# A change to a kernel

A Trainium2 kernel in raw Bass. Each change is traced through the code before it is run; then its result is given, and at the end why.

## The inputs

From the reference program:

~~~python
kernel_name = 'mk_xattn_ffn_d1_seqx_r8_42ee46'
~~~

The reference program's inputs, by name, type and shape:

~~~text
x: float32 [16, 100, 256]
ctx_2048: float32 [16, 1444, 256]
L0_xattn_Wq: float32 [256, 256]
L0_xattn_bq: float32 [256]
L0_xattn_Wkv: float32 [256, 512]
L0_xattn_bkv: float32 [512]
L0_xattn_Wp: float32 [256, 256]
L0_xattn_bp: float32 [256]
L0_ffn_Wr: float32 [256, 8]
L0_ffn_br: float32 [8]
L0_ffn_W1: float32 [256, 1024]
L0_ffn_b1: float32 [1024]
L0_ffn_W2: float32 [1024, 256]
L0_ffn_b2: float32 [256]
L0_ffn_A1: float32 [8, 16, 256]
L0_ffn_B1: float32 [8, 1024, 16]
L0_ffn_A2: float32 [8, 16, 1024]
L0_ffn_B2: float32 [8, 256, 16]
~~~

## The kernel

This version passes the check below. Parts that the changes do not touch are left out, as marked.

~~~python
from contextlib import ExitStack
import concourse.bass as bass
import numpy as np
from concourse import mybir
F32 = mybir.dt.float32
BF16 = mybir.dt.bfloat16
F16 = mybir.dt.float16
ALU = mybir.AluOpType
ACT = mybir.ActivationFunctionType
AX = mybir.AxisListType
RMAX = bass.bass_isa.ReduceOp.max
ds = bass.ds
P = 128
BATCH, SEQ, D = 16, 100, 256
H, HD = 16, 16
NQ = BATCH * SEQ
NK = 16 * 1444
E, R, FF = 8, 16, 1024
DC = D // P
FC = FF // P
LORA_SCALE = 2.0
EPS = 1e-5
QMAX = 127.0
PMAX = 255.0
SMIN = 1e-8
RNE = 12582912.0
INT_STEP = 2.0 ** -24
QT_TILES = 13
NQP = QT_TILES * P
XTILES = 16
TPS = 4
STEP = TPS * P
Q_STEPS = XTILES // TPS
K_STEPS = NK // STEP
STEPS = Q_STEPS + K_STEPS + 1
RING = 3
LOOP_AT = Q_STEPS + 1
LOOP_N = (STEPS - 1 - RING - LOOP_AT) // RING
BODIES = 12
CHUNKS = 2 * BODIES
CSTEP = 962
CSIZE = NK - (CHUNKS - 1) * CSTEP
CHALF = CSIZE // 2
JOBS = 2 * QT_TILES
BLOCKS, BODY_C = 4, 3
QB = NQ // BLOCKS
GROUPS, GT = 15, 4
BTILES = GROUPS * GT
TILES = BODY_C * BTILES + 1
LASTK = NK - P
DUP = BODY_C * BTILES * P - LASTK
YR = 5
LAG_SUM, LAG_PV = 1, 2
S2_RING = 3
SINGLE = (2, 6, 10, 14)
JOBS_AT = [1 if s in SINGLE else 2 for s in range(GROUPS)]
REGION = BTILES * P
REGIONS = [(0, REGION), (REGION, REGION), (2 * REGION, NK - 2 * REGION)]
KROWS = ((0, 0), (16, 0), (32, 0), (48, 1), (64, 1), (80, 2))
QROWS = ((0, 0), (16, 1), (32, 2), (48, 0), (64, 1), (80, 0))
NROW = 6 * HD
MROW = NROW + 3
SROWS = (0, 16, 32, 64, 80, 96)
HALVES = ((0, 48), (64, 112))
QS_PARTS = ((0, 7), (7, QT_TILES))
VCH = 20
VPARTS = GROUPS // 5
SLOTS_BLOCK = BODY_C * JOBS + 2
SLOTS_HEAD = BLOCKS * SLOTS_BLOCK + 2
assert sum(JOBS_AT) == JOBS and CSIZE % 2 == 0 and DUP == 64
assert Q_STEPS + 1 + RING * LOOP_N <= STEPS - 2
EPI_SLOT = 6
ITEMS = FC * E
BATCH_I = 8
AR, CR = 4, 16
R_STEPS = 8 + 2 * 9 + 1
class Step:
    def __init__(self, first, i=None):
        self.first, self.i = first, i
        self.n = first if i is None else first + RING * i
        self.r = first % RING
    def uses(self, since):
        u = (self.first - since) // RING + 1
        return u if self.i is None else u + self.i
    def __add__(self, k):
        return Step(self.first + k, self.i)
def prep_slots(eng, slot):
    for k in range(-1, LOOP_AT):
        slot(Step(k))
    with eng.Fori(0, LOOP_N) as i:
        for s in range(RING):
            slot(Step(LOOP_AT + s, i))
    for k in range(LOOP_AT + RING * LOOP_N, STEPS + 1):
        slot(Step(k))
def has(k, first=0):
    return k.i is not None or first <= k.first < STEPS
def build(nc, x, ctx, Wq, bq, Wkv, bkv, Wp, bp, Wr, br, W1, b1, W2, b2, A1, B1, A2, B2, out):
    stack = ExitStack()
    with stack:
        def sem(name):
            return stack.enter_context(nc.semaphore(name))
        def dram(name, shape, dt):
            return nc.dram_tensor(name, shape, dt, kind="Internal").ap()
        def tensors(st):
            return lambda name, shape, dt: st.enter_context(nc.sbuf_tensor(name, shape, dt))
# ... lines 106 to 112 left out
        psum = stack.enter_context(nc.psum_tensor("psum", [P, 8, 512], F32))
        sb = tensors(stack)
# ... lines 115 to 126 left out
        O = sb("O", [SEQ, BLOCKS * H + 1, BLOCKS, HD], F32)
# ... lines 128 to 145 left out
        with ExitStack() as st:
            sb = tensors(st)
            K3 = sb("K3", [P, 2, NK], BF16)
            QT = sb("QT", [P, 3, NQP], BF16)
            QS = sb("QS", [P, NQP], BF16)
# ... lines 151 to 154 left out
            mT = sb("mT", [3 * QT_TILES, P], BF16)
            vwin = sb("vwin", [P, VPARTS, VCH, HD], F16)
            vxw = sb("vxw", [P, HD], F16)
            acc_s = sb("acc_s", [P, QB], F32)
            rsum = sb("rsum", [SEQ, BLOCKS], F32)
            with ExitStack() as st2:
                sb = tensors(st2)
                y = sb("y", [P, YR, GT, QB], F32)
                yx = sb("yx", [P, QB], F32)
                xh = sb("xh", [P, YR, GT, QB], F16)
                xhx = sb("xhx", [P, QB], F16)
            with ExitStack() as st2:
                sb = tensors(st2)
                vin = sb("vin", [P, VCH, D], F32)
                vo = sb("vo", [P, H, VCH, HD], F16)
                vinx = sb("vinx", [P, D], F32)
                vox = sb("vox", [P, H, HD], F16)
        with ExitStack() as st:
            sb = tensors(st)
            x1 = sb("x1", [SEQ, BATCH, D], F32)
            wp = sb("wp", [P, DC, D], F32)
            bp_r = sb("bp_r", [SEQ, D], F32)
            st2n = sb("st2n", [SEQ, 3, BATCH], F32)
            hT = sb("hT", [P, DC, NQ], F32)
            wr = sb("wr", [P, DC, E], F32)
            br_r = sb("br_r", [SEQ, E], F32)
            lg = sb("lg", [SEQ, 4, BATCH, E], F32)
            lgs = sb("lgs", [SEQ, 2, BATCH], F32)
            iota_e = sb("iota_e", [SEQ, E], F32)
            combT = sb("combT", [E, NQ], F32)
            combS = sb("combS", [E, QB], F32)
            sel_e = sb("sel_e", [E, E, P], F32)
            combB = sb("combB", [P, E, QB], F32)
            w1 = sb("w1", [P, DC, FF], F32)
            w2 = sb("w2", [P, FC, D], F32)
            b1c = sb("b1c", [P, FC], F32)
            b2_r = sb("b2_r", [E, D], F32)
            a1T = sb("a1T", [P, DC, P], F32)
            b1T = sb("b1T", [R * E, FF], F32)
            a2T = sb("a2T", [P, FC, P], F32)
            b2x = sb("b2x", [P, 2, D], F32)
            mask_d = sb("mask_d", [P, E], F32)
            t1d = sb("t1d", [P, E, QB], F32)
            mix = sb("mix", [P, FC, QB], F32)
            t2s = sb("t2s", [P, 2, QB], F32)
            res = sb("res", [SEQ, BLOCKS, D], F32)
            iota_i = sb("iota_i", [SEQ, E], mybir.dt.int32)
            with ExitStack() as st2:
                sb = tensors(st2)
                attn = sb("attn", [SEQ, BATCH, D], F32)
                sq2 = sb("sq2", [SEQ, BATCH, D], F32)
                oT = sb("oT", [P, DC, QB], F32)
                a1 = sb("a1", [P, D], F32)
                a2 = sb("a2", [P, FF], F32)
                b1n = sb("b1n", [P, FC, E, R], F32)
                b2n = sb("b2n", [P, DC, 2, 4, 32], F32)
            with ExitStack() as st2:
                sb = tensors(st2)
                act_a = sb("act_a", [P, AR, QB], F32)
                act_c = sb("act_c", [P, CR, QB], F32)
        pool_passed, sp_passed, pe_passed = sem("pool_passed"), sem("sp_passed"), sem("pe_passed")
        weights_in, x_in, ident_ready, zeroed = sem("weights_in"), sem("x_in"), sem("ident_ready"), sem("zeroed")
# ... lines 217 to 232 left out
        k1_in, qs_in = [sem(f"k1_in{j}") for j in range(2)], [sem(f"qs_in{j}") for j in range(2)]
        k_in = [sem(f"k_in{r}") for r in range(3)]
        q_in, m_in = sem("q_in"), sem("m_in")
        v_in = [sem(f"v_in{q}") for q in range(VPARTS)]
        vxw_in = sem("vxw_in")
        main_init, ones_ready, ring_init = sem("main_init"), sem("ones_ready"), sem("ring_init")
        s1_ready, s1_free = sem("s1_ready"), sem("s1_free")
        m_step, m3_ready, mt_copied = sem("m_step"), sem("m3_ready"), sem("mt_copied")
        s2_ready, exp_done = sem("s2_ready"), sem("exp_done")
        summed, summed_x = sem("summed"), sem("summed_x")
        rounded_y, rounded_yx = sem("rounded_y"), sem("rounded_yx")
        table_ready = sem("table_ready")
        pv_done, pv_done_x = sem("pv_done"), sem("pv_done_x")
        evicted, rsum_done = sem("evicted"), sem("rsum_done")
        fw_in, x1_in, out_stored = sem("fw_in"), sem("x1_in"), sem("out_stored")
        b2n_zero, f_const, f_zero = sem("b2n_zero"), sem("f_const"), sem("f_zero")
        w_turned, w_ready, attn_ready = sem("w_turned"), sem("w_ready"), sem("attn_ready")
        o_turned, oT_ready, o_proj, x1_ready = sem("o_turned"), sem("oT_ready"), sem("o_proj"), sem("x1_ready")
        ln2_step, ln2_root, h_turned, hT_ready = sem("ln2_step"), sem("ln2_root"), sem("h_turned"), sem("hT_ready")
        logits, r_step, r_exp, comb_ready = sem("logits"), sem("r_step"), sem("r_exp"), sem("comb_ready")
        comb_turned, combT_ready, comb_spread = sem("comb_turned"), sem("combT_ready"), sem("comb_spread")
# ... lines 254 to 256 left out
        def wait_prep_stores(eng):
            for r in range(RING):
                last = Step(STEPS - 1 - (STEPS - 1 - r) % RING)
                eng.wait_ge(k_stored[r], 48 * last.uses(r))
                eng.wait_ge(v_stored[r], 16 * last.uses(Q_STEPS + (r - Q_STEPS) % RING))
        def kv_psum(j):
            return psum[:, 2 + j, :]
        ct_psum, kt_psum = psum[:, 0:2, :], psum[:, 6:8, :]
        def qi_psum(c):
            return psum[:, 2 * c:2 * c + 2, :].rearrange("p a n -> p (a n)").bitcast(BF16)
        def s1_buf(n):
            return psum[:, 2 * (n % 2):2 * (n % 2) + 2, :]
        def s2_bank(j):
            return psum[:, 4 + j % S2_RING, 0:QB]
        ACC = psum[:, 7, 0:QB]
        def block_of(h, b):
            return BLOCKS * h + b
        def groups_before(h, b, c):
            return BODY_C * GROUPS * block_of(h, b) + GROUPS * c
        def tiles_before(h, b, c):
            return TILES * block_of(h, b) + 1 + BTILES * c
        def body_of(h, b, c):
            return BODIES * h + BODY_C * b + c
        PRO_SLOTS = BODIES * JOBS + 2
        def s1_at(h, b, c, pass1):
            if pass1:
                return PRO_SLOTS + SLOTS_HEAD * h + SLOTS_BLOCK * b + JOBS * c
            return PRO_SLOTS + SLOTS_HEAD * (H - 1) + 2 * b
        def bodies(eng, body, head_start=lambda h, pass1: None):
            with eng.Fori(0, H - 1) as h:
                head_start(h, True)
                with eng.Fori(0, BLOCKS) as b:
                    body(h, b, 0, True)
                    with eng.Fori(1, BODY_C) as c:
                        body(h, b, c, True, later=True)
                body(h, None, None, True)
            head_start(H - 1, False)
            with eng.Fori(0, BLOCKS) as b:
                body(H - 1, b, 0, False)
                with eng.Fori(1, BODY_C) as c:
                    body(H - 1, b, c, False, later=True)
        FW = 16 * (10 + E + E * DC)
        T2 = psum[:, 4:6, 0:QB]
        def item(i):
            pair, e, f2 = i // (2 * E), i % (2 * E) // 2, i % 2
            return 2 * pair + f2, e, 2 * (pair % 2) + f2
        def pool_after(pool):
            pool.wait_ge(s1_free, 2 + s1_at(H - 1, BLOCKS, 0, False) + 2)
            pool.memset(b2n[:], 0.0).then_inc(b2n_zero, 1)
            pool.iota(iota_i[:], pattern=[[1, E]], base=0, channel_multiplier=0).then_inc(f_const, 1)
            pool.memset(sel_e[:], 0.0).then_inc(f_zero, 1)
            pool.memset(mask_d[:], 0.0).then_inc(f_zero, 1)
            pool.wait_ge(f_zero, 2)
            pool.affine_select(out=sel_e[:], in_=sel_e[:], compare_op=ALU.not_equal, fill=1.0, base=0,
                               pattern=[[-1, E], [0, P]], channel_multiplier=1).then_inc(f_const, 1)
            seen = 2
            for step, value in ((0, 1.0), (1, -1.0)):
                for r in range(R):
                    m = mask_d[:, step:E]
                    pool.affine_select(out=m, in_=m, compare_op=ALU.not_equal, fill=value, base=-r,
                                       pattern=[[-R, E - step]], channel_multiplier=1).then_inc(f_zero, 1)
                    seen += 1
                    pool.wait_ge(f_zero, seen)
            pool.sem_inc(f_const, 1)
            with pool.Fori(0, BLOCKS) as b:
                for i in range(ITEMS):
                    f, e, _ = item(i)
                    pool.wait_ge(c_made, AR + ITEMS * b + i + 1)
                    if e == 0:
                        if i < 2:
                            pool.wait_ge(block_done, b)
                        pool.sem_inc(pool_passed, 1)
                        pool.tensor_scalar(mix[:, f, :], act_c[:, i % CR, :], 1.0, 0.0, ALU.mult, ALU.add)\
                            .then_inc(mixed, 1)
                    else:
                        pool.wait_ge(mixed, CR + ITEMS * b + i - 1)
                        pool.tensor_tensor(mix[:, f, :], mix[:, f, :], act_c[:, i % CR, :], ALU.add).then_inc(mixed, 1)
        def act_after(act):
# ... lines 335 to 351 left out
            act.activation(combT[:].rearrange("p (b n) -> p b n", b=BLOCKS), psum[0:E, 0:4, 0:QB], ACT.Copy)\
                .then_inc(combT_ready, 1)
            with act.Fori(0, BLOCKS) as b:
                for e in range(E):
                    act.wait_ge(comb_spread, E * b + e + 1)
# ... lines 357 to 359 left out
                for i in range(ITEMS):
                    f, e, bank = item(i)
                    act.wait_ge(p_ready, ITEMS * b + i + 1)
                    act.wait_ge(c_made, ITEMS * b + i + 1)
                    act.activation(act_a[:, i % AR, :], psum[:, bank, 0:QB], ACT.Gelu_apprx_tanh, bias=b1c[:, f:f + 1])\
                        .then_inc(a_ready, 1)
                act.wait_ge(t2_done_c, CR // BATCH_I + (ITEMS // BATCH_I) * (b + 1))
                act.wait_ge(block_done, b)
                act.activation(t2s[:], T2, ACT.Copy).then_inc(t2_copied, 1)
        def dve_after(dve):
            dve.wait_ge(x1_in, 16)
            dve.wait_ge(fw_in, FW)
            rows = O[:, 1:, :, :].rearrange("p (h b) s d -> p (b s) h d", h=H)
            for hh in range(H):
                last = dve.tensor_tensor(attn[:, :, hh * HD:(hh + 1) * HD], rows[:, :, hh, :],
                                         vscale[0:SEQ, hh * HD:(hh + 1) * HD].unsqueeze(1).to_broadcast([SEQ, BATCH, HD]),
                                         ALU.mult)
            last.then_inc(attn_ready, 1)
            dve.tensor_tensor(x1[:], x1[:], bp_r[:].unsqueeze(1).to_broadcast([SEQ, BATCH, D]), ALU.add)\
                .then_inc(ln2_step, 1)
            dve.wait_ge(ln2_step, 1)
# ... lines 381 to 385 left out
            for b in range(BLOCKS):
                dve.wait_ge(o_proj, b + 1)
                at = 2 * (b % 2)
                dve.tensor_tensor(x1[:, BLOCKS * b:BLOCKS * (b + 1), :], psum[0:SEQ, at:at + 2, :].rearrange("p a (s n) -> p (a s) n", n=D),
                                  x1[:, BLOCKS * b:BLOCKS * (b + 1), :], ALU.add).then_inc(x1_ready, 1)
            dve.wait_ge(x1_ready, BLOCKS)
            dve.tensor_reduce(st2n[:, 0, :], x1[:], AX.X, ALU.add).then_inc(ln2_step, 1)
            dve.wait_ge(ln2_step, 2)
            dve.tensor_scalar(st2n[:, 1, :], st2n[:, 0, :], 1.0 / D, None, ALU.mult).then_inc(ln2_step, 1)
# ... lines 395 to 409 left out
            def then(ins):
                nonlocal n
                n += 1
                ins.then_inc(r_step, 1)
                dve.wait_ge(r_step, n)
            def per_row(v):
                return v.unsqueeze(2).to_broadcast([SEQ, BATCH, E])
            p, q, s0 = lg[:, 1, :, :], lg[:, 0, :, :], lgs[:, 0, :]
            iota_b = iota_e[:].unsqueeze(1).to_broadcast([SEQ, BATCH, E])
            dve.wait_ge(logits, 1)
            dve.wait_ge(f_const, 3)
            then(dve.tensor_tensor(lg[:, 0, :, :], psum[0:SEQ, 4, 0:BATCH * E].rearrange("p (t e) -> p t e", e=E),
                                   br_r[:].unsqueeze(1).to_broadcast([SEQ, BATCH, E]), ALU.add))
# ... lines 423 to 445 left out
            with dve.Fori(0, BLOCKS) as b:
# ... lines 447 to 449 left out
                for e in range(E):
                    last = dve.tensor_scalar(t1d[:, e, :], psum[:, 6, 0:QB], mask_d[:, e:e + 1], None, ALU.mult)
                last.then_inc(t1d_ready, 1)
                for i in range(ITEMS):
# ... lines 454 to 461 left out
                        .then_inc(c_made, 1)
                dve.wait_ge(rows_ready, b + 1)
                dve.wait_ge(out_stored, 16 * b)
                dve.tensor_tensor(res[:], psum[0:SEQ, 6:8, :].rearrange("p a (s n) -> p (a s) n", n=D),
                                  x1[:, ds(BLOCKS * b, BLOCKS), :], ALU.add).then_inc(block_done, 1)
        def pe_after(pe):
            pe.wait_ge(fw_in, FW)
            pe.wait_ge(s1_free, 2 + s1_at(H - 1, BLOCKS, 0, False) + 2)
            for c in range(DC):
                last = pe.transpose(psum[:, 0, c * P:(c + 1) * P], a1[:, c * P:(c + 1) * P], identf[:])
            last.then_inc(w_turned, 1)
            for c in range(FC):
                last = pe.transpose(psum[:, 1 + c // 4, c % 4 * P:(c % 4 + 1) * P], b1n[:, c, :, :].rearrange("p e r -> p (e r)"), identf[:])
            last.then_inc(w_turned, 1)
            for c in range(FC):
                last = pe.transpose(psum[:, 3 + c // 4, c % 4 * P:(c % 4 + 1) * P], a2[:, c * P:(c + 1) * P], identf[:])
            last.then_inc(w_turned, 1)
            for half in range(2):
                for c in range(DC):
                    last = pe.transpose(psum[:, 5, (half * DC + c) * P:(half * DC + c + 1) * P],
                                        b2n[:, c, half, :, :].rearrange("p g r -> p (g r)"), identf[:])
            last.then_inc(w_turned, 1)
            pe.wait_ge(attn_ready, 1)
# ... lines 485 to 527 left out
            def t2_batch(b, k):
                pe.wait_ge(c_made, AR + ITEMS * b + BATCH_I * (k + 1))
                if k == 0:
                    pe.wait_ge(t2_copied, b)
                for f2 in range(2):
                    for g in range(4):
                        i = BATCH_I * k + 2 * g + f2
                        f, e, _ = item(i)
                        last = pe.matmul(psum[32 * g:32 * g + R, 4 + e // 4, 0:QB], a2T[:, f, e * R:(e + 1) * R],
                                         act_c[:, i % CR, :], start=(f == 0), stop=(f == FC - 1), skip_group_check=True)
                last.then_inc(t2_done_c, 1)
# ... lines 539 to 580 left out
        def _(sp):
            sp.dma_start(wkv[:], Wkv.rearrange("(c p) n -> p c n", p=P)).then_inc(weights_in, 16)
            sp.dma_start(wq[:], Wq.rearrange("(c p) n -> p c n", p=P)).then_inc(weights_in, 16)
            sp.dma_start(bkv_r[:], bkv.partition_broadcast(P)).then_inc(weights_in, 16)
            sp.dma_start(bq_r[:], bq.partition_broadcast(P)).then_inc(weights_in, 16)
            full = NQ // P
            sp.dma_start(xn[:, 0:full, :], x_rows[0:full * P, :].rearrange("(t p) d -> p t d", p=P)).then_inc(x_in, 16)
            sp.dma_start(xn[0:NQ - full * P, full, :], x_rows[full * P:NQ, :]).then_inc(x_in, 16)
            def key_row(k):
                if k.i is None and k.first == STEPS - 1:
                    return NK - STEP
                return (k.n - Q_STEPS) * STEP
            def load(k):
                if not has(k, Q_STEPS):
                    return
                if k.i is not None or k.first >= Q_STEPS + RING:
                    sp.wait_ge(src_turned, k.n - RING + 1)
                sp.dma_start(src[:, k.r, :, :], ctx_rows[ds(key_row(k), STEP), :].rearrange("(t p) d -> p t d", p=P))\
                    .then_inc(src_in[k.r], 16)
            def store_v(k):
                if not has(k, Q_STEPS):
                    return
                sp.wait_ge(biased, TPS * (k.n + 1))
                if k.i is None and k.first == STEPS - 1:
                    sp.dma_start(v32_d[(TILES - 1) * P:TILES * P, :], kv[:, k.r, TPS - 1, D:2 * D])\
                        .then_inc(v_stored[k.r], 16)
                else:
                    sp.dma_start(v32_d[ds(key_row(k), STEP), :].rearrange("(t p) d -> p t d", p=P),
                                 kv[:, k.r, :, D:2 * D]).then_inc(v_stored[k.r], 16)
# ... lines 610 to 625 left out
            def slot(k):
                load(k + RING)
                store_v(k)
                store_k(k + -1)
# ... lines 630 to 635 left out
            sp.wait_ge(v_max, STEPS - Q_STEPS)
            def load_region(head, parity, r):
                at, size = REGIONS[r]
                for row, i in KROWS:
                    sp.dma_start(K3[row:row + HD, parity, at:at + size],
                                 kT_d[i, ds(head * HD, HD), at:at + size]).then_inc(k_in[r], 16)
            def load_q(head, ring):
                for row, i in QROWS:
                    sp.dma_start(QT[row:row + HD, ring, :], qT_d[i, ds(head * HD, HD), 0:NQP]).then_inc(q_in, 16)
            def load_qs(head, piece):
                first, end = QS_PARTS[piece]
                for row in SROWS:
                    sp.dma_start(QS[row:row + HD, first * P:end * P], qi_d[ds(head * HD, HD), first * P:end * P])\
                        .then_inc(qs_in[piece], 16)
            def load_k1(head, cp, j):
                for k, (top, end) in enumerate(HALVES):
                    keys = ds((2 * cp + j) * CSTEP + k * CHALF, CHALF)
                    sp.dma_start(K1[top:end, j, 0:CHALF], kT_d[:, ds(head * HD, HD), keys]).then_inc(k1_in[j], 16)
            def after_job(slot):
                sp.wait_ge(s1_ready, slot + 1)
            for piece in range(2):
                load_qs(0, piece)
            for j in range(2):
                load_k1(0, 0, j)
            load_q(0, 0)
            for r in range(3):
                load_region(0, 0, r)
            sp.wait_ge(q_in, 96)
            load_q(1, 1)
            for r in range(3):
                sp.wait_ge(k_in[r], 96)
                load_region(1, 1, r)
            with sp.Fori(0, 9) as c:
                sp.wait_ge(vo_ready, c)
                sp.dma_start(vin[:], v32_d[ds(c * VCH * P, VCH * P), :].rearrange("(t p) d -> p t d", p=P))\
                    .then_inc(vin_in, 16)
                after_job(JOBS * c + QT_TILES - 1)
                load_k1(0, c + 1, 0)
                after_job(JOBS * c + JOBS - 1)
                load_k1(0, c + 1, 1)
                sp.wait_ge(vo_ready, c + 1)
                sp.dma_start(v_d.rearrange("(h c) p n -> c p h n", c=9)[ds(c, 1), :, :, :].rearrange("c p h n -> (c p) h n"),
                             vo[:].rearrange("p h t d -> p h (t d)")).then_inc(vo_stored, 16)
            sp.dma_start(vinx[:], v32_d[(TILES - 1) * P:TILES * P, :]).then_inc(vx_in, 16)
            sp.wait_ge(vx_zero, 1)
            sp.dma_start(vx_d.rearrange("h p d -> p h d"), vox[:]).then_inc(vx_stored, 16)
            for c in range(9, BODIES):
                after_job(JOBS * c + QT_TILES - 1)
                load_k1((c + 1) // BODIES, (c + 1) % BODIES, 0)
                if c == BODIES - 1:
                    after_job(JOBS * c + QT_TILES + QS_PARTS[0][1] - 1)
                    load_qs(1, 0)
                after_job(JOBS * c + JOBS - 1)
                load_k1((c + 1) // BODIES, (c + 1) % BODIES, 1)
                if c == BODIES - 1:
                    load_qs(1, 1)
            sp.wait_ge(vx_stored, 16)
            sp.wait_ge(vo_stored, 16 * 9)
            for q in range(VPARTS):
                sp.dma_start(vwin[:, q, :, :].rearrange("p t d -> p (t d)"), v_d[q, :, :]).then_inc(v_in[q], 16)
            sp.dma_start(vxw[:], vx_d[0, :, :]).then_inc(vxw_in, 16)
            def next_values(h, b, c, last, head_end):
                carry = 0 if last else (BODY_C * b + c + 1) // BODIES
                base = s1_at(h, b, c, True) + 2
                nxt = BODY_C * b + c + 1
                head = h + 1 + nxt // BODIES
                for q in range(VPARTS):
                    if not last and q == 0:
                        after_job(base + QT_TILES - 1)
                        load_k1(head % H, nxt % BODIES, 0)
                    if not last and q == 1 and head_end:
                        after_job(base + QT_TILES + QS_PARTS[0][1] - 1)
                        load_qs((h + 2) % H, 0)
                    if not last and q == 2:
                        after_job(base + JOBS - 1)
                        load_k1(head % H, nxt % BODIES, 1)
                        if head_end:
                            load_qs((h + 2) % H, 1)
                    sp.wait_ge(pv_done, YR + groups_before(h, b, c) + 5 * (q + 1))
                    sp.dma_start(vwin[:, q, :, :].rearrange("p t d -> p (t d)"),
                                 v_d[ds((h + carry) * 9 + 3 * ((c + 1) % BODY_C) + q, 1), :, :]
                                 .rearrange("a p n -> (a p) n")).then_inc(v_in[q], 16)
            def blocks(h, b, last, refill):
                head = (h if last else h + (b + 1) // BLOCKS)
                for c in range(BODY_C):
                    next_values(h, b, c, last, refill and c == BODY_C - 1)
                    if c == 0:
                        sp.wait_ge(pv_done_x, block_of(h, b) + 1)
                        sp.dma_start(vxw[:], vx_d[ds(head, 1), :, :].rearrange("a p n -> (a p) n"))\
                            .then_inc(vxw_in, 16)
                    if refill:
                        nxt = (h + 2) % H
                        load_region(nxt, h % 2, c)
            with sp.Fori(0, H - 1) as h:
                sp.wait_ge(q_in, 96 * (h + 2))
                load_q((h + 2) % H, (h + 2) % 3)
                with sp.Fori(0, BLOCKS - 1) as b:
                    blocks(h, b, False, False)
                blocks(h, BLOCKS - 1, False, True)
            with sp.Fori(0, BLOCKS) as b:
                blocks(H - 1, b, True, False)
            for j in range(2):
                sp.wait_ge(k1_in[j], 32 * (BODIES * H + 1))
            for piece in range(2):
                sp.wait_ge(qs_in[piece], 96 * (H + 1))
            sp.wait_ge(s1_free, 2 + s1_at(H - 1, BLOCKS, 0, False) + 2)
            sp.dma_start(x1[:], x.rearrange("b s d -> s b d")).then_inc(x1_in, 16)
            sp.dma_start(wp[:], Wp.rearrange("(c p) n -> p c n", p=P)).then_inc(fw_in, 16)
            sp.dma_start(bp_r[:], bp.partition_broadcast(SEQ)).then_inc(fw_in, 16)
            sp.dma_start(wr[:], Wr.rearrange("(c p) n -> p c n", p=P)).then_inc(fw_in, 16)
            sp.dma_start(br_r[:], br.partition_broadcast(SEQ)).then_inc(fw_in, 16)
            sp.dma_start(w1[:], W1.rearrange("(c p) n -> p c n", p=P)).then_inc(fw_in, 16)
            sp.dma_start(w2[:], W2.rearrange("(c p) n -> p c n", p=P)).then_inc(fw_in, 16)
            sp.dma_start(b1c[:], b1.rearrange("(c p) -> p c", p=P), allow_slow_non_contiguous=True).then_inc(fw_in, 16)
            sp.dma_start(b2_r[:], b2.partition_broadcast(E)).then_inc(fw_in, 16)
            sp.dma_start(a1[:], A1.rearrange("e r d -> (e r) d")).then_inc(fw_in, 16)
            sp.dma_start(a2[:], A2.rearrange("e r f -> (e r) f")).then_inc(fw_in, 16)
            sp.wait_ge(b2n_zero, 1)
            for e in range(E):
                sp.dma_start(b1n[:, :, e, :], B1[e].rearrange("(c p) r -> p c r", p=P)).then_inc(fw_in, 16)
            for e in range(E):
                for c in range(DC):
                    sp.dma_start(b2n[:, c, e // 4, e % 4, 0:R], B2[e, c * P:(c + 1) * P, :]).then_inc(fw_in, 16)
            with sp.Fori(0, BLOCKS) as b:
                sp.wait_ge(block_done, b + 1)
                sp.dma_start(out.rearrange("b s d -> s b d")[:, ds(BLOCKS * b, BLOCKS), :], res[:]).then_inc(out_stored, 16)
            sp.wait_ge(out_stored, 16 * BLOCKS)
        @block.gpsimd
        def _(pool):
# ... lines 765 to 773 left out
            pool.wait_ge(zeroed, 9)
            diag = dict(compare_op=ALU.not_equal, fill=1.0, base=0, pattern=[[-1, P]], channel_multiplier=1)
            pool.affine_select(out=identf[:], in_=identf[:], **diag).then_inc(ident_ready, 1)
            pool.affine_select(out=identb[:], in_=identb[:], **diag).then_inc(ident_ready, 1)
            for g in range(4):
                pool.affine_select(out=sel[:], in_=sel[:], compare_op=ALU.not_equal, fill=1.0,
                                   base=-32 * g, pattern=[[-1, HD + 1]], channel_multiplier=1).then_inc(zeroed, 1)
                pool.wait_ge(zeroed, 10 + g)
            pool.memset(ones_x[0:DUP, :], 0.0).then_inc(ident_ready, 1)
# ... lines 783 to 829 left out
            pool.wait_ge(ring_init, 2)
            def body(h, b, c, pass1, later=False):
                if b is None:
                    return
                if not later:
                    pool.wait_ge(exp_done, S2_RING + tiles_before(h, b, 0))
                    pool.wait_ge(pv_done_x, block_of(h, b))
                    pool.sem_inc(pool_passed, 1)
                    pool.tensor_scalar(xhx[:], yx[:], INT_STEP, 0.0, ALU.mult, ALU.add).then_inc(rounded_yx, 1)
                for g in range(GROUPS):
                    pool.wait_ge(exp_done, S2_RING + tiles_before(h, b, c) + GT * (g + 1))
                    pool.wait_ge(pv_done, groups_before(h, b, c) + g + 1)
                    pool.sem_inc(pool_passed, 1)
                    pool.tensor_scalar(xh[:, g % YR, :, :], y[:, g % YR, :, :], INT_STEP, 0.0, ALU.mult, ALU.add)\
                        .then_inc(rounded_y, 1)
            bodies(pool, body)
            pool_after(pool)
        @block.scalar
        def _(act):
            act.wait_ge(ln_step, 6)
            act.activation(stat[:, 2, :], stat[:, 1, :], ACT.Sqrt).then_inc(ln_root, 1)
            act.wait_ge(weights_in, 64)
            act.mul(wq[:], wq[:], HD ** -0.5).then_inc(wq_scaled, 1)
            act.mul(bq_r[:], bq_r[:], HD ** -0.5).then_inc(wq_scaled, 1)
            def slot(k):
# ... lines 855 to 861 left out
                if has(j):
                    act.wait_ge(k_turned, j.n + 1)
                    if j.i is not None or j.first >= RING:
                        act.wait_ge(k_stored[j.r], 48 * (j.uses(j.r) - 1))
                        act.wait_ge(part2, j.n - RING + 1)
                    act.activation(part[0][:, j.r, :, :], kt_psum, ACT.Copy).then_inc(part0, 1)
                    act.wait_ge(rest0, j.n + 1)
                    act.activation(part[1][:, j.r, :, :], rest[:, j.r, :, :], ACT.Copy).then_inc(part1, 1)
            prep_slots(act, slot)
            act.wait_ge(qi_turned, 1)
            for c in range(DC):
                act.activation(qintT[:, c, :], qi_psum(c)[:, 0:NQP], ACT.Copy).then_inc(qi_copied, 1)
            def mt_copy(head, at):
                act.wait_ge(s1_ready, at + 2)
                act.wait_ge(m_in, 16 * head)
                act.activation(mT[:], psum[0:3 * QT_TILES, 0, :].bitcast(BF16)[:, 0:P], ACT.Copy)\
                    .then_inc(mt_copied, 1)
                act.wait_ge(mt_copied, head + 1)
                act.sem_inc(s1_free, 2)
                act.dma_start(QT[NROW:MROW, head % 3, :].rearrange("r (t c) -> r t c", c=P), mT[:]).then_inc(m_in, 16)
# ... lines 882 to 887 left out
            act.wait_ge(table_ready, 1)
            def body(h, b, c, pass1, later=False):
                if b is None:
                    mt_copy(h + 1, s1_at(h, BLOCKS, 0, True))
# ... lines 892 to 915 left out
        def _(dve):
# ... lines 917 to 994 left out
            def job(cp, t, j, at, n):
                dve.wait_ge(s1_ready, at + n + 1)
                dve.tensor_reduce(mpart[:, t, ds(2 * cp + j, 1)], s1_buf(n)[:, :, 0:CHALF], AX.XY, ALU.max)\
                    .then_inc(s1_free, 1)
            def maxima(head, at):
                dve.wait_ge(s1_free, 2 + at)
                steps = 6 * head
                dve.tensor_reduce(mx[:, 0, :], mpart[:], AX.X, ALU.max).then_inc(m_step, 1)
# ... lines 1003 to 1030 left out
            def outputs(B, at, n):
                dve.wait_ge(s1_ready, at + n + 2)
                view = s1_buf(n)[0:SEQ, 0, 0:32 * BLOCKS].rearrange("p (s k) -> p s k", k=32)
                dve.reciprocal(rsum[:], view[:, :, HD]).then_inc(rsum_done, 1)
                dve.wait_ge(rsum_done, B + 1)
                dve.tensor_tensor(O[:, ds(B, 1), :, :].rearrange("p a s d -> p (a s) d"), view[:, :, 0:HD],
                                  rsum[:].unsqueeze(2).to_broadcast([SEQ, BLOCKS, HD]), ALU.mult).then_inc(s1_free, 2)
            def body(h, b, c, pass1, later=False):
                if b is None:
                    maxima(h + 1, s1_at(h, BLOCKS, 0, True))
# ... lines 1041 to 1059 left out
        def _(pe):
# ... lines 1061 to 1107 left out
            last.then_inc(qi_turned, 1)
            def job(head, cp, t, j, at, n, first=False):
                if t == 0:
                    pe.wait_ge(k1_in[j], 32 * (BODIES * head + cp + 1))
                for piece in range(2):
                    if first and j == 0 and t == QS_PARTS[piece][0]:
                        pe.wait_ge(qs_in[piece], 96 * (head + 1))
                pe.wait_ge(s1_free, at + n + 1)
                for k in range(2):
                    top, end = HALVES[k]
                    last = pe.matmul(s1_buf(n)[:, k, 0:CHALF], QS[top:end, t * P:(t + 1) * P], K1[top:end, j, 0:CHALF],
                                     start=True, stop=True)
                last.then_inc(s1_ready, 1)
            def maxima(head, at):
                pe.wait_ge(m3_ready, head + 1)
                pe.wait_ge(s1_free, at + 2)
                pe.transpose(psum[0:3 * QT_TILES, 0, :].bitcast(BF16)[:, 0:P], m3[:].rearrange("p a t -> p (a t)"),
                             identb[:]).then_inc(s1_ready, 2)
# ... lines 1126 to 1139 left out
            pe.wait_ge(ring_init, 2)
            pe.wait_ge(v_in[VPARTS - 1], 16)
            def turn_out(B, at, n):
                pe.wait_ge(evicted, B + 1)
                pe.wait_ge(s1_free, at + n + 1)
                for s in range(BLOCKS):
                    last = pe.matmul(s1_buf(n)[0:SEQ, 0, 32 * s:32 * s + HD + 1], acc_s[:, s * SEQ:(s + 1) * SEQ], sel[:],
                                     start=True, stop=True, skip_group_check=True)
                last.then_inc(s1_ready, 2)
            def sum_group(T, g, start):
                if g >= 0:
                    pe.wait_ge(exp_done, S2_RING + T + GT * (g + 1))
                for j in range(GT):
                    last = pe.matmul(ACC[32 * j:32 * j + HD + 1, :], ones[:], y[:, g % YR, j, :],
                                     start=(start and j > 0), stop=True, skip_group_check=True)
                last.then_inc(summed, 1)
            def value_group(before, g):
                if g >= 0 and g % 5 == 0:
                    pe.wait_ge(v_in[g // 5], 16 * (before + 1))
                pe.wait_ge(rounded_y, YR + g + 1 + GROUPS * before)
                for j in range(GT):
                    last = pe.matmul(ACC[32 * j:32 * j + HD, :], vwin[:, g % GROUPS // 5, GT * (g % 5) + j, :],
                                     xh[:, g % YR, j, :],
                                     start=False, stop=True, skip_group_check=True)
                last.then_inc(pv_done, 1)
            def body(h, b, c, pass1, later=False):
# ... lines 1166 to 1171 left out
                T = tiles_before(h, b, c)
                queries = QT[0:MROW, h % 3, ds(b * QB, QB)]
                done = extra = 0
                def score_tile(s, j):
                    if s < GROUPS:
                        t = GT * s + j
                        pe.wait_ge(exp_done, T + t + 1)
                        pe.matmul(s2_bank(t), K3[0:MROW, h % 2, ds(c * REGION + t * P, P)], queries,
                                  start=True, stop=True).then_inc(s2_ready, 1)
                def next_jobs(count):
                    nonlocal done
                    for _ in range(count if pass1 else 0):
                        job(h + 1, BODY_C * b + c, done % QT_TILES, done // QT_TILES, at, done + extra, not later)
                        done += 1
                for s in range(GROUPS):
# ... lines 1187 to 1205 left out
                    if not later and g == 1:
                        pe.wait_ge(vxw_in, 16 * (block_of(h, b) + 1))
                        pe.wait_ge(rounded_yx, block_of(h, b) + 1)
                        pe.matmul(ACC[0:HD, :], vxw[:], xhx[:], start=False, stop=True,
# ... lines 1210 to 1213 left out
                    if not later and s == EPI_SLOT:
                        turn_out(block_of(h, b), at, done)
                        extra = 2
            def head_start(h, pass1):
                pe.wait_ge(m_in, 16 * (h + 1))
                pe.wait_ge(q_in, 96 * (h + 1))
                for r in range(3):
                    pe.wait_ge(k_in[r], 96 * (h + 1))
                pe.sem_inc(pe_passed, 1)
            bodies(pe, body, head_start)
# ... lines 1224 to 1230 left out
_INS = ['x', 'ctx_2048', 'L0_xattn_Wq', 'L0_xattn_bq', 'L0_xattn_Wkv', 'L0_xattn_bkv', 'L0_xattn_Wp', 'L0_xattn_bp',
        'L0_ffn_Wr', 'L0_ffn_br', 'L0_ffn_W1', 'L0_ffn_b1', 'L0_ffn_W2', 'L0_ffn_b2', 'L0_ffn_A1', 'L0_ffn_B1',
        'L0_ffn_A2', 'L0_ffn_B2']
_OUTS = [((16, 100, 256), 'float32')]
def kernel(**inputs):
# ... lines 1236 to 1241 left out
    for name in _INS:
        a = _np.ascontiguousarray(inputs[name])
        arrays[f"in_{name}_dram"] = a
        args.append(nc.dram_tensor(f"in_{name}_dram", a.shape, _mybir.dt.from_np(a.dtype), kind="ExternalInput").ap())
    for i, (shape, dtype) in enumerate(_OUTS):
        dt = _mybir.dt.from_np(_np.dtype(dtype))
        args.append(nc.dram_tensor(f"out_{i}_dram", shape, dt, kind="ExternalOutput").ap())
# ... lines 1249 to 1253 left out
~~~

## The check

Each version is built for the chip and then run in the instruction-level simulator with its race detector on. The run must end, and the outputs must be finite and agree with the reference within bounds. A version can fail by a data race, a semaphore race, a deadlock, NaN or inf, wrong values, a read of memory that it has not written, or a refusal by the build. The simulator fills memory that was never written with NaN and refuses most reads of bytes that still belong to an earlier tile.

## Change 1, to the kernel above

~~~diff
--- before.py
+++ after.py
@@ -171,43 +171,43 @@
                 vox = sb("vox", [P, H, HD], F16)
         with ExitStack() as st:
             sb = tensors(st)
-            x1 = sb("x1", [SEQ, BATCH, D], F32)
+            a1 = sb("a1", [P, D], F32)
+            a2 = sb("a2", [P, FF], F32)
+            b1n = sb("b1n", [P, FC, E, R], F32)
+            b2n = sb("b2n", [P, DC, 2, 4, 32], F32)
             wp = sb("wp", [P, DC, D], F32)
             bp_r = sb("bp_r", [SEQ, D], F32)
+            wr = sb("wr", [P, DC, E], F32)
+            br_r = sb("br_r", [SEQ, E], F32)
+            sel_e = sb("sel_e", [E, E, P], F32)
+            w1 = sb("w1", [P, DC, FF], F32)
+            w2 = sb("w2", [P, FC, D], F32)
+            b1c = sb("b1c", [P, FC], F32)
+            b2_r = sb("b2_r", [E, D], F32)
+            mask_d = sb("mask_d", [P, E], F32)
+            iota_i = sb("iota_i", [SEQ, E], mybir.dt.int32)
+            x1 = sb("x1", [SEQ, BATCH, D], F32)
             st2n = sb("st2n", [SEQ, 3, BATCH], F32)
             hT = sb("hT", [P, DC, NQ], F32)
-            wr = sb("wr", [P, DC, E], F32)
-            br_r = sb("br_r", [SEQ, E], F32)
             lg = sb("lg", [SEQ, 4, BATCH, E], F32)
             lgs = sb("lgs", [SEQ, 2, BATCH], F32)
             iota_e = sb("iota_e", [SEQ, E], F32)
             combT = sb("combT", [E, NQ], F32)
             combS = sb("combS", [E, QB], F32)
-            sel_e = sb("sel_e", [E, E, P], F32)
             combB = sb("combB", [P, E, QB], F32)
-            w1 = sb("w1", [P, DC, FF], F32)
-            w2 = sb("w2", [P, FC, D], F32)
-            b1c = sb("b1c", [P, FC], F32)
-            b2_r = sb("b2_r", [E, D], F32)
             a1T = sb("a1T", [P, DC, P], F32)
             b1T = sb("b1T", [R * E, FF], F32)
             a2T = sb("a2T", [P, FC, P], F32)
             b2x = sb("b2x", [P, 2, D], F32)
-            mask_d = sb("mask_d", [P, E], F32)
             t1d = sb("t1d", [P, E, QB], F32)
             mix = sb("mix", [P, FC, QB], F32)
             t2s = sb("t2s", [P, 2, QB], F32)
             res = sb("res", [SEQ, BLOCKS, D], F32)
-            iota_i = sb("iota_i", [SEQ, E], mybir.dt.int32)
             with ExitStack() as st2:
                 sb = tensors(st2)
                 attn = sb("attn", [SEQ, BATCH, D], F32)
                 sq2 = sb("sq2", [SEQ, BATCH, D], F32)
                 oT = sb("oT", [P, DC, QB], F32)
-                a1 = sb("a1", [P, D], F32)
-                a2 = sb("a2", [P, FF], F32)
-                b1n = sb("b1n", [P, FC, E, R], F32)
-                b2n = sb("b2n", [P, DC, 2, 4, 32], F32)
             with ExitStack() as st2:
                 sb = tensors(st2)
                 act_a = sb("act_a", [P, AR, QB], F32)
@@ -301,23 +301,6 @@
             pair, e, f2 = i // (2 * E), i % (2 * E) // 2, i % 2
             return 2 * pair + f2, e, 2 * (pair % 2) + f2
         def pool_after(pool):
-            pool.wait_ge(s1_free, 2 + s1_at(H - 1, BLOCKS, 0, False) + 2)
-            pool.memset(b2n[:], 0.0).then_inc(b2n_zero, 1)
-            pool.iota(iota_i[:], pattern=[[1, E]], base=0, channel_multiplier=0).then_inc(f_const, 1)
-            pool.memset(sel_e[:], 0.0).then_inc(f_zero, 1)
-            pool.memset(mask_d[:], 0.0).then_inc(f_zero, 1)
-            pool.wait_ge(f_zero, 2)
-            pool.affine_select(out=sel_e[:], in_=sel_e[:], compare_op=ALU.not_equal, fill=1.0, base=0,
-                               pattern=[[-1, E], [0, P]], channel_multiplier=1).then_inc(f_const, 1)
-            seen = 2
-            for step, value in ((0, 1.0), (1, -1.0)):
-                for r in range(R):
-                    m = mask_d[:, step:E]
-                    pool.affine_select(out=m, in_=m, compare_op=ALU.not_equal, fill=value, base=-r,
-                                       pattern=[[-R, E - step]], channel_multiplier=1).then_inc(f_zero, 1)
-                    seen += 1
-                    pool.wait_ge(f_zero, seen)
-            pool.sem_inc(f_const, 1)
             with pool.Fori(0, BLOCKS) as b:
                 for i in range(ITEMS):
                     f, e, _ = item(i)
@@ -657,15 +640,7 @@
                 load_qs(0, piece)
             for j in range(2):
                 load_k1(0, 0, j)
-            load_q(0, 0)
-            for r in range(3):
-                load_region(0, 0, r)
-            sp.wait_ge(q_in, 96)
-            load_q(1, 1)
-            for r in range(3):
-                sp.wait_ge(k_in[r], 96)
-                load_region(1, 1, r)
-            with sp.Fori(0, 9) as c:
+            for c in range(9):
                 sp.wait_ge(vo_ready, c)
                 sp.dma_start(vin[:], v32_d[ds(c * VCH * P, VCH * P), :].rearrange("(t p) d -> p t d", p=P))\
                     .then_inc(vin_in, 16)
@@ -676,6 +651,14 @@
                 sp.wait_ge(vo_ready, c + 1)
                 sp.dma_start(v_d.rearrange("(h c) p n -> c p h n", c=9)[ds(c, 1), :, :, :].rearrange("c p h n -> (c p) h n"),
                              vo[:].rearrange("p h t d -> p h (t d)")).then_inc(vo_stored, 16)
+                if c in (0, 3):
+                    if c == 3:
+                        sp.wait_ge(q_in, 96)
+                    load_q(c // 3, c // 3)
+                if c < 6:
+                    if c >= 3:
+                        sp.wait_ge(k_in[c % 3], 96)
+                    load_region(c // 3, c // 3, c % 3)
             sp.dma_start(vinx[:], v32_d[(TILES - 1) * P:TILES * P, :]).then_inc(vx_in, 16)
             sp.wait_ge(vx_zero, 1)
             sp.dma_start(vx_d.rearrange("h p d -> p h d"), vox[:]).then_inc(vx_stored, 16)
@@ -715,7 +698,27 @@
                     sp.dma_start(vwin[:, q, :, :].rearrange("p t d -> p (t d)"),
                                  v_d[ds((h + carry) * 9 + 3 * ((c + 1) % BODY_C) + q, 1), :, :]
                                  .rearrange("a p n -> (a p) n")).then_inc(v_in[q], 16)
-            def blocks(h, b, last, refill):
+            def load_ffn(part):
+                if part == 0:
+                    sp.dma_start(wp[:], Wp.rearrange("(c p) n -> p c n", p=P)).then_inc(fw_in, 16)
+                    sp.dma_start(bp_r[:], bp.partition_broadcast(SEQ)).then_inc(fw_in, 16)
+                    sp.dma_start(wr[:], Wr.rearrange("(c p) n -> p c n", p=P)).then_inc(fw_in, 16)
+                    sp.dma_start(br_r[:], br.partition_broadcast(SEQ)).then_inc(fw_in, 16)
+                    sp.dma_start(w1[:], W1.rearrange("(c p) n -> p c n", p=P)).then_inc(fw_in, 16)
+                    sp.dma_start(w2[:], W2.rearrange("(c p) n -> p c n", p=P)).then_inc(fw_in, 16)
+                    sp.dma_start(b1c[:], b1.rearrange("(c p) -> p c", p=P), allow_slow_non_contiguous=True).then_inc(fw_in, 16)
+                if part == 1:
+                    sp.dma_start(b2_r[:], b2.partition_broadcast(E)).then_inc(fw_in, 16)
+                    sp.dma_start(a1[:], A1.rearrange("e r d -> (e r) d")).then_inc(fw_in, 16)
+                    sp.dma_start(a2[:], A2.rearrange("e r f -> (e r) f")).then_inc(fw_in, 16)
+                    for e in range(E):
+                        sp.dma_start(b1n[:, :, e, :], B1[e].rearrange("(c p) r -> p c r", p=P)).then_inc(fw_in, 16)
+                if part == 2:
+                    sp.wait_ge(b2n_zero, 1)
+                    for e in range(E):
+                        for c in range(DC):
+                            sp.dma_start(b2n[:, c, e // 4, e % 4, 0:R], B2[e, c * P:(c + 1) * P, :]).then_inc(fw_in, 16)
+            def blocks(h, b, last, refill, ffn=False):
                 head = (h if last else h + (b + 1) // BLOCKS)
                 for c in range(BODY_C):
                     next_values(h, b, c, last, refill and c == BODY_C - 1)
@@ -723,6 +726,8 @@
                         sp.wait_ge(pv_done_x, block_of(h, b) + 1)
                         sp.dma_start(vxw[:], vx_d[ds(head, 1), :, :].rearrange("a p n -> (a p) n"))\
                             .then_inc(vxw_in, 16)
+                    if ffn:
+                        load_ffn(c)
                     if refill:
                         nxt = (h + 2) % H
                         load_region(nxt, h % 2, c)
@@ -732,7 +737,10 @@
                 with sp.Fori(0, BLOCKS - 1) as b:
                     blocks(h, b, False, False)
                 blocks(h, BLOCKS - 1, False, True)
-            with sp.Fori(0, BLOCKS) as b:
+            for r in range(3):
+                sp.wait_ge(k_in[r], 96 * (H + 1))
+            blocks(H - 1, 0, True, False, ffn=True)
+            with sp.Fori(1, BLOCKS) as b:
                 blocks(H - 1, b, True, False)
             for j in range(2):
                 sp.wait_ge(k1_in[j], 32 * (BODIES * H + 1))
@@ -740,22 +748,6 @@
                 sp.wait_ge(qs_in[piece], 96 * (H + 1))
             sp.wait_ge(s1_free, 2 + s1_at(H - 1, BLOCKS, 0, False) + 2)
             sp.dma_start(x1[:], x.rearrange("b s d -> s b d")).then_inc(x1_in, 16)
-            sp.dma_start(wp[:], Wp.rearrange("(c p) n -> p c n", p=P)).then_inc(fw_in, 16)
-            sp.dma_start(bp_r[:], bp.partition_broadcast(SEQ)).then_inc(fw_in, 16)
-            sp.dma_start(wr[:], Wr.rearrange("(c p) n -> p c n", p=P)).then_inc(fw_in, 16)
-            sp.dma_start(br_r[:], br.partition_broadcast(SEQ)).then_inc(fw_in, 16)
-            sp.dma_start(w1[:], W1.rearrange("(c p) n -> p c n", p=P)).then_inc(fw_in, 16)
-            sp.dma_start(w2[:], W2.rearrange("(c p) n -> p c n", p=P)).then_inc(fw_in, 16)
-            sp.dma_start(b1c[:], b1.rearrange("(c p) -> p c", p=P), allow_slow_non_contiguous=True).then_inc(fw_in, 16)
-            sp.dma_start(b2_r[:], b2.partition_broadcast(E)).then_inc(fw_in, 16)
-            sp.dma_start(a1[:], A1.rearrange("e r d -> (e r) d")).then_inc(fw_in, 16)
-            sp.dma_start(a2[:], A2.rearrange("e r f -> (e r) f")).then_inc(fw_in, 16)
-            sp.wait_ge(b2n_zero, 1)
-            for e in range(E):
-                sp.dma_start(b1n[:, :, e, :], B1[e].rearrange("(c p) r -> p c r", p=P)).then_inc(fw_in, 16)
-            for e in range(E):
-                for c in range(DC):
-                    sp.dma_start(b2n[:, c, e // 4, e % 4, 0:R], B2[e, c * P:(c + 1) * P, :]).then_inc(fw_in, 16)
             with sp.Fori(0, BLOCKS) as b:
                 sp.wait_ge(block_done, b + 1)
                 sp.dma_start(out.rearrange("b s d -> s b d")[:, ds(BLOCKS * b, BLOCKS), :], res[:]).then_inc(out_stored, 16)
@@ -842,7 +834,28 @@
                     pool.sem_inc(pool_passed, 1)
                     pool.tensor_scalar(xh[:, g % YR, :, :], y[:, g % YR, :, :], INT_STEP, 0.0, ALU.mult, ALU.add)\
                         .then_inc(rounded_y, 1)
-            bodies(pool, body)
+            def ffn_constants(h, pass1):
+                if pass1:
+                    return
+                for r in range(3):
+                    pool.wait_ge(k_in[r], 96 * (H + 1))
+                pool.memset(b2n[:], 0.0).then_inc(b2n_zero, 1)
+                pool.iota(iota_i[:], pattern=[[1, E]], base=0, channel_multiplier=0).then_inc(f_const, 1)
+                pool.memset(sel_e[:], 0.0).then_inc(f_zero, 1)
+                pool.memset(mask_d[:], 0.0).then_inc(f_zero, 1)
+                pool.wait_ge(f_zero, 2)
+                pool.affine_select(out=sel_e[:], in_=sel_e[:], compare_op=ALU.not_equal, fill=1.0, base=0,
+                                   pattern=[[-1, E], [0, P]], channel_multiplier=1).then_inc(f_const, 1)
+                seen = 2
+                for step, value in ((0, 1.0), (1, -1.0)):
+                    for r in range(R):
+                        m = mask_d[:, step:E]
+                        pool.affine_select(out=m, in_=m, compare_op=ALU.not_equal, fill=value, base=-r,
+                                           pattern=[[-R, E - step]], channel_multiplier=1).then_inc(f_zero, 1)
+                        seen += 1
+                        pool.wait_ge(f_zero, seen)
+                pool.sem_inc(f_const, 1)
+            bodies(pool, body, ffn_constants)
             pool_after(pool)
         @block.scalar
         def _(act):
~~~

### Trace

1. Hunks in diff order.
 - FFN tensors are reordered; a1, a2, b1n, b2n leave the nested stack for the front, and x1 moves behind iota_i.
 - `pool_after` loses its `s1_free` wait and the constant code (b2n, iota_i, sel_e, mask_d; b2n_zero, f_const, f_zero).
 - The `Fori(0, 9)` prologue on sp becomes a Python loop. `load_q` and `load_region` of heads 0 and 1 move into trips 0..5 (q_in, k_in).
 - `load_ffn(part)` is added, and `blocks` gets `ffn`.
 - Head 15 on sp waits `k_in[r]` at 96*(H+1), peels block 0 with the FFN loads, and loops blocks 1..3.
 - The FFN loads after the final `s1_free` wait are removed; x1 stays.
 - pool gets `ffn_constants` as `head_start`.

2. Where do the early tensors lie? K3 is first in its stack: 2*23104*2 = 92416 bytes per partition, parity 0 at 0..46208. In bytes: a1 1024, a2 4096 (5120), b1n 4096 (9216), b2n 2048 (11264), wp 2048 (13312), bp_r 1024 (14336), wr 64 and br_r 32 (14432), sel_e 4096 (18528), w1 8192 (26720), w2 8192 (34912), b1c 32, b2_r 1024 (35968), mask_d and iota_i 64 (36032). All end 10 KB inside parity 0. x1 occupies 36032..52416 and enters parity 1, but its DMA still follows the final `s1_free` wait.

3. Space. The outer FFN set was 121312 + 35968 = 157280 minus the nested attn set; taken directly, the new outer set ends at res, 132576. With attn, sq2, oT it reaches 168544; with act_a and act_c 164576. The old outer set was 11264 smaller and its first nested set 11264 larger, so the peak stays 168544. It fits as before.

4. Is parity 0 idle in head 15? PE reads `K3[0:MROW, h % 2, ...]`, and 15 % 2 = 1. The last reader of parity 0 is head 14. At h = 14, sp refills `load_region(0, 0, c)`, a dummy write into parity 0 issued after `pv_done` reaches YR + groups_before(14,3,c) + 15, so every score of that region has been consumed. Batches per region: 2 in the prologue plus 15 in the loop = 17, at 96 each = 1632 = 96*(H+1). That wait needs every increment, so it means all dummy writes have landed; the Trainium skill's DMA page says a full count is what shows the data landed. Both sp and pool wait for it. The overlap is closed for both writers. Rows 96..98 are not refilled by DMA, but pool has also passed `exp_done` for head 14's tiles, which follow PE's reads.

5. Can pool's new wait deadlock? It sits before body(15,0,0). For region 2, sp needs `pv_done` of head 14's last group. With LAG_PV = 2 those value matmuls belong to slots 0 and 1 of PE's head 15 body. They need `rounded_y` for head 14's groups 13 and 14, which pool issues before reaching `head_start(15)`. PE's `head_start(15)` needs k_in 1536, q_in 1536 and m_in 256, none from pool's head 15. `rounded_yx` of block 60 is needed only at g == 1, and group 0 of head 15 at s = 3. The y ring has five groups; group 0 needs the slot of group 10, rounded already. So PE reaches `value_group(-1)`, sp issues the last region, the DMAs land, and pool goes on. The result is a delay, not a cycle. The body lines are partly left out; the printed ones carry no contrary wait.

6. b2n: pool memsets it and increments b2n_zero; `load_ffn(2)` waits for 1 before its 16 DMAs. Pool's memset needs only step 5's wait. fw_in: part 0 has 7, part 1 has 3 + 8, part 2 has 16, in all 34. FW = 16*(10+8+16) = 16*34. The counts agree, and readers wait for the full total.

7. fw_in no longer implies the end of attention. Who relied on that? pe_after waits for fw_in and then `s1_free` itself. dve_after waits `x1_in` 16, issued after final `s1_free`. Pool's remaining loop waits `c_made`, which follows the DVE's own x1_in wait. act_after's first lines are left out; its printed Gelu needs p_ready and c_made, and no printed line uses fw_in alone.

8. Constants: f_zero reaches 2 before sel_e and mask_d are selected; then each of 32 selects is followed by its own wait. f_const gets iota, sel_e and the final sem_inc = 3, and DVE waits 3. The ops and engine are unchanged; no PSUM is touched.

9. Prologue on sp. Trip 0: after the two jobs and the v_d store, load_q(0,0) and load_region(0,0,0). Trips 1, 2: regions 1, 2. Trip 3: waits q_in 96, load_q(1,1), waits k_in[0] 96, region 0 parity 1. Trip 5: region 2. Totals are q_in 192 and k_in 192 each, as the head loop expects. Do trips need these loads? `after_job` needs prologue jobs, which read QS and K1 and wait k1_in and qs_in, not k_in or q_in. PE's k_in wait is in head_start, after the prologue; lines 1126 to 1139 are left out. No printed wait makes a cycle.

10. Peeled block: `blocks(15, 0, True, False, ffn=True)` uses integers. `pv_done` thresholds are 5 + 675*4 + ..., since block_of = 60. The loop from 1 gives block_of 61..63, so vxw and vwin loads keep their counts. `load_ffn(c)` runs for c = 0, 1, 2 once.

11. Moved tensors against late DMAs. QT spans 92416..102400, now under b1T, a2T, b2x and t1d, formerly under t1d and mix. The last dummy load_q (q_in 1632) has no final wait on sp. Before the change x1 also overlaid the dummy K3 batch with only the `s1_free` wait, so ordering of such final loads would have to come through left-out PE lines 1224 to 1230, ahead of `s1_free`; they are not guessed at. The writers of a2T follow w_turned, itself behind PE's `s1_free` wait. vwin, near 110 KB, goes from mix to t1d, whose writer also follows later PE work. No printed line shows a break.

12. Weighing: the riskiest new access is pool's memset of b2n, with the weight DMAs, over K3 parity 0 while head 15 runs. The k_in 96*(H+1) waits and `h % 2` = 1 close it. The residual risk is late loads under moved tensors and unseen waits in act_after. The forecast is a pass.

Verdict before the run: it passes the check (chance of passing: 85 in 100).

### Result

The version failed with a data race.

~~~text
RaceCondition: Single-core race (core 0)
WRITE(t1d) without proper synchronization with prior op WRITE(vwin) that updates v_in0 to 3088, but this WRITE only waited on v_in0 >= 3072. The prior op is SDMA packets on HWDGE queue of SP (qSPDynamicHW) engines 0,1,2,3,4,5,6,7,8,9,10,11,12,13,14,15 (#2328 on engine 0).
Prior Instruction I-1321 :  SP DMACopy wait:S[pv_done]>=R[SP_tmp_1318] out=[dt.float16@vwin_set:[[960, 128], [1, 320]]] in=[dt.float16@v_int_set+5529600:[[320, 128], [1, 320]]] queue=qSPDynamicHW mode=Copy oob_is_err=True cce_op=AluOpType.bypass single_packet=False ant_dge_precooked=True  update:S[v_in0]+=16
Current Instruction I-6330 : DVE TensorScalarPtr out=[dt.float32@t1d_set+2400:[[3200, 128], [1, 400]]] in=[dt.float32@psum_set+3072:[[4096, 128], [1, 400]], dt.float32@mask_d_set+6:[[8, 128], [1, 1]]] op0=AluOpType.mult reverse0=False op1=AluOpType.bypass reverse1=False apply_transpose=False is_tensor_scalar_addr=False is_scalar_tensor_tensor=False is_tensor_tensor_scan=False negate_second_output=False 
~~~

## Trying a fix

`next_values` refills `vwin` after every body, even the last. Each `v_in[q]` thus gets 1 + 12 * 16 = 193 increments, 3088; PE's last `value_group` wait is 3072. The t1d write (e = 6) meets that final load. Moving the four nested tensors and others forward put `t1d` over `vwin`. The moved `fw_in` loads now precede that load, so `dve.wait_ge(fw_in, FW)` no longer stands behind it. Only x1 follows: 100 partitions, by the Trainium skill's DMA page ten engines, whose completions likely cover only part of sixteen. Needed: a full-count wait before DVE goes on. On SP before x1, it reaches DVE through `x1_in`. The same slip: `vxw_in` ends at 1040 against 1024. `q_in` ends at 1632 against 1536, under early-written tensors, so its wait precedes the FFN loads.

~~~diff
--- before.py
+++ after.py
@@ -740,4 +740,5 @@
             for r in range(3):
                 sp.wait_ge(k_in[r], 96 * (H + 1))
+            sp.wait_ge(q_in, 96 * (H + 1))
             blocks(H - 1, 0, True, False, ffn=True)
             with sp.Fori(1, BLOCKS) as b:
@@ -747,4 +748,7 @@
             for piece in range(2):
                 sp.wait_ge(qs_in[piece], 96 * (H + 1))
+            for q in range(VPARTS):
+                sp.wait_ge(v_in[q], 16 * (BODIES * H + 1))
+            sp.wait_ge(vxw_in, 16 * (BLOCKS * H + 1))
             sp.wait_ge(s1_free, 2 + s1_at(H - 1, BLOCKS, 0, False) + 2)
             sp.dma_start(x1[:], x.rearrange("b s d -> s b d")).then_inc(x1_in, 16)
~~~

SP reaches 3088, 1040 and 1632 from loads it has already issued, so the waits cannot close a cycle. DVE's `x1_in` wait then covers vwin and vxw, `c_made` carries that to Pool, and `fw_in` carries the QT wait to PE. No tensor moves and no count changes. The remaining risk is a later overlap among `mix`, `act_c` or `res` that the first race hid, or a left-out wait; neither looks likely. Chance of passing: 88 in 100.

The patched version passed the check.

The patched version passed, so the full waits before x1 remove the reported race. This cures the fault for the simulator's check; the patched version was not run on a chip. The `vxw_in` and `q_in` waits were not tested alone. Neither load needed one, so calling them the same slip was wrong. The last `load_q` precedes the last `load_region` calls, which run on all 16 engines, and SP already waits for their full `k_in` counts. None of the moved FFN loads writes over `QT`. The last `vxw` load, issued at c = 0 of the last block, precedes the `vwin` loads of c = 1, which run on all 16 engines and bring `v_in[q]` to 3072, and PE waits for that value. Only the `v_in` waits mend the fault. SP gives up issuing x1 while the last value loads are in flight; the early FFN loads stay.

## Why change 1 failed

By the Trainium skill's DMA page, a semaphore increment lands only after that engine's earlier writes. In the passing kernel the FFN loads came after the last prefetch, several over 128 partitions, so DVE's `fw_in` wait covered all 16 engines. There `vwin` lay under `mix`, whose writer follows DVE through `c_made`.

By the same page a chip lacks this order too, so a late packet could overwrite `t1d`. The long work between probably makes it rare (inferred, not run).

The trace in hindsight. Step 11 placed `vwin` correctly ("vwin, near 110 KB, goes from mix to t1d") and closed it with "whose writer also follows later PE work". It assumed that later PE work implies the prefetch had landed. Step 10 checked only that the load counts were kept, never the final wait.

Step 7 asked who relied on `fw_in` for the end of attention, but considered compute alone and not outstanding DMAs. It accepted `x1_in` without asking how many engines that load uses.

Step 3's "121312 + 35968 = 157280 minus the nested attn set" is not a derivation of the outer size. The old outer set is 132576 - 11264 = 121312, and its peak of 168544 stands.

Step 11 also says that before the change x1 overlaid the dummy K3 batch "with only the `s1_free` wait". That is false: sp also waited for the full `k1_in` and `qs_in` counts first. The last QS loads were issued after the dummy loads of regions 0 and 1, where x1 lay.

Step 11 left the last `load_q` open; the full `k_in` waits that step 4 cites already cover it. Its closing "No printed line shows a break" is false: the printed refill in `next_values` runs after the last body too, and no printed wait asks for 3088.

To carry over. When loads move earlier on a DMA queue, list every prefetch whose final semaphore value nobody waits for and ask whether the moved loads' completion was what covered it. On the SP and ACT queues a later DMA covers only the engines it uses, so check the slowest dimension, other than those of size 1, of both its access patterns too.
